# A change to a kernel

A Trainium2 kernel in Tile. Each change is traced through the code before it is run; then its result is given, and at the end why.

## The reference

~~~python
import numpy as np
import jax
import jax.numpy as jnp
def _softmax(x, axis=-1):
    return jax.nn.softmax(x, axis=axis)
def _gelu(x):
    return jax.nn.gelu(x, approximate=True)
def _silu(x):
    return jax.nn.silu(x)
def _sigmoid(x):
    return jax.nn.sigmoid(x)
def _layernorm(x, axis=-1, eps=1e-05):
    m = jnp.mean(x, axis=axis, keepdims=True)
    v = jnp.var(x, axis=axis, keepdims=True)
    return (x - m) / jnp.sqrt(v + eps)
def _scatter_add(tgt, idx, src, axis=0):
    return tgt.at[idx].add(src)
def _segment_sum(src, seg, n):
    return jax.ops.segment_sum(src, seg, n)
kernel_name = 'mk_cond_resid_d1_seqx_r2_4806c4'
def setup_inputs(seed: int=0):
    np.random.seed(seed)
    _w = jnp.asarray
    def _rec_inputs():
        import jax
        import jax.numpy as jnp
        _rk = jax.random.key(seed)
        x = 0.000341 + 1 * jax.random.normal(jax.random.fold_in(_rk, 1), (4, 1024, 512), jnp.float32)
        _lenS = 1024 - jax.random.randint(jax.random.fold_in(_rk, 7), (4,), 0, max(1, 1024 // 4) + 1, jnp.int32)
        _lenS2 = 1024 - jax.random.randint(jax.random.fold_in(_rk, 8), (4,), 0, max(1, 1024 // 4) + 1, jnp.int32)
        cond_512 = -0.003599 + 1.01223 * jax.random.normal(jax.random.fold_in(_rk, 11), (4, 256), jnp.float32)
        return (x, cond_512)
    x, cond_512 = _rec_inputs()
    def _L0_cond_setup():
        import jax, jax.numpy as jnp
        import numpy as np
        B, L, D = (8, 1024, 512)
        key = jax.random.key(seed)
        k0, k1, k2, k3 = jax.random.split(key, 4)
        hidden0 = jax.random.normal(k0, (B, D // 2), dtype=jnp.float32)
        hidden1 = jax.random.normal(k1, (B, D // 2), dtype=jnp.float32)
        x = jax.random.normal(k2, (B, L, D), dtype=jnp.float32)
        W = jax.random.normal(k3, (3 * D, D), dtype=jnp.float32) * (1.0 / np.sqrt(3 * D))
        b = jnp.zeros((D,), dtype=jnp.float32)
        return {'hidden0': hidden0, 'hidden1': hidden1, 'x': x, 'W': W, 'b': b}
    _L0_cond_all = _L0_cond_setup()
    _L0_cond_in = {k: v for k, v in _L0_cond_all.items() if k in ('W', 'b')}
    del _L0_cond_all
    return {'x': x, 'cond_512': cond_512, 'L0_cond_W': _L0_cond_in['W'], 'L0_cond_b': _L0_cond_in['b']}
def reference(x, cond_512, L0_cond_W, L0_cond_b):
    import jax
    import jax.numpy as jnp
    def _L0_cond_ref(hidden0, hidden1, x, W, b):
        import jax, jax.numpy as jnp
        import numpy as np
        B, L, D = (8, 1024, 512)
        hidden = jnp.concatenate([hidden0, hidden1], axis=-1)
        x_mean = jnp.mean(x, axis=1, keepdims=True)
        ones_L = jnp.ones((1, L, 1), dtype=x.dtype)
        fused = jnp.concatenate([x, x_mean * ones_L, hidden[:, None, :] * ones_L], axis=-1)
        relation = jax.nn.relu(jnp.einsum('bld,do->blo', fused, W) + b)
        return relation
    x = x + _L0_cond_ref(cond_512, cond_512, x, L0_cond_W, L0_cond_b)
    return x
_drawn_inputs = setup_inputs
def setup_inputs(seed=0):
    import zlib
    import numpy as np
    out = dict(_drawn_inputs(seed))
    spreads = {'L0_cond_b': (0.0, 0.1)}
    factors = {}
    for name, (base, spread) in spreads.items():
        noise = np.random.default_rng([zlib.crc32(name.encode()), seed]).standard_normal(out[name].shape)
        drawn = base * np.exp(spread * noise) if base else spread * noise
        out[name] = jnp.asarray(drawn.astype(out[name].dtype))
    for name, factor in factors.items():
        out[name] = (out[name] * factor).astype(out[name].dtype)
    return out
~~~

## The kernel

This version passes the check below.

~~~python
from contextlib import ExitStack
import concourse.bass as bass
import concourse.tile as tile
from concourse import mybir
from concourse.masks import make_identity
from concourse._compat import with_exitstack
F32 = mybir.dt.float32
F32R = mybir.dt.float32r
BF16 = mybir.dt.bfloat16
AF = mybir.ActivationFunctionType
ALU = mybir.AluOpType
AX = mybir.AxisListType
PSUM = bass.MemoryType.PSUM
N_WARM = 9
class Plan:
    HANDOVER = 0.2
    PATIENCE = 0.1
    def __init__(self, engines):
        self.free = dict.fromkeys(engines, 0.0)
        self.todo, self.done, self.log = {}, {}, []
    def add(self, key, costs, deps, due, emit, later=0.0):
        assert key not in self.todo, key
        self.todo[key] = (costs, list(deps), due, emit, later)
    def latest_starts(self):
        due = {key: v[2] for key, v in self.todo.items()}
        followers = {key: 0 for key in self.todo}
        for _, deps, _, _, _ in self.todo.values():
            for d in deps:
                if d in followers:
                    followers[d] += 1
        ready = [key for key, n in followers.items() if not n]
        start = {}
        while ready:
            key = ready.pop()
            costs, deps, _, _, _ = self.todo[key]
            start[key] = due[key] - min(costs.values())
            for d in deps:
                if d in due:
                    same = self.todo[d][0].keys() == costs.keys()
                    due[d] = min(due[d], start[key] - (0 if same else self.HANDOVER + self.todo[d][4]))
                    followers[d] -= 1
                    if not followers[d]:
                        ready.append(d)
        return start
    def run(self):
        latest = self.latest_starts()
        assert len(latest) == len(self.todo)
        while self.todo:
            could = []
            for key, (costs, deps, _, _, _) in self.todo.items():
                if not all(d in self.done for d in deps):
                    continue
                options = []
                for engine, cost in costs.items():
                    start = self.free[engine]
                    for d in deps:
                        end, later, by = self.done[d]
                        if by != engine:
                            end += later + self.HANDOVER
                        start = max(start, end)
                    options.append((start + cost, start, engine, cost))
                _, start, engine, cost = min(options)
                could.append((start, latest[key], key, engine, cost))
            assert could, list(self.todo.items())[:8]
            first = min(could, key=lambda t: t[:2])
            start, _, key, engine, cost = min(
                (t for t in could if t[3] == first[3] and t[0] <= first[0] + self.PATIENCE),
                key=lambda t: (t[1], t[0]),
            )
            _, _, _, emit, later = self.todo.pop(key)
            self.log.append((start, engine, key, start - self.free[engine]))
            self.free[engine] = start + cost
            self.done[key] = (start + cost, later, engine)
            emit(engine)
@with_exitstack
def kernel_body(
    ctx: ExitStack,
    tc: tile.TileContext,
    x: bass.AP,
    cond: bass.AP,
    W: bass.AP,
    b: bass.AP,
    out: bass.AP,
):
    nc = tc.nc
    B, L, D = x.shape
    H = cond.shape[1]
    P = 128
    Q = 32
    NQ = P // Q
    J = D // P
    KH = H // P
    NK = L // P
    NT = B * NK
    G = 4
    S_BUFS = 15
    O_BANKS = 5
    Z_BUFS = 3
    X_BUFS = 4
    O_BUFS = 12
    FIRST = 7.3
    NEVER = 1000.0
    TURN_PE = (0, 1, 2, 3)
    SINGLY = 2
    KEEP = 4
    LO_POOL = {(r, u, j) for r in (1, 2) for u in (0, 1) for j in (1, 3)}
    N_FILL = 4
    const = ctx.enter_context(tc.tile_pool(name="const", bufs=1))
    xpool = ctx.enter_context(tc.tile_pool(name="xpool", bufs=X_BUFS))
    zpool = ctx.enter_context(tc.tile_pool(name="zpool", bufs=Z_BUFS))
    spool = ctx.enter_context(tc.tile_pool(name="spool", bufs=S_BUFS))
    small = ctx.enter_context(tc.tile_pool(name="small", bufs=2))
    opool = ctx.enter_context(tc.tile_pool(name="opool", bufs=O_BUFS))
    ps_o = ctx.enter_context(tc.tile_pool(name="ps_o", bufs=O_BANKS, space=PSUM))
    ps_x = ctx.enter_context(tc.tile_pool(name="ps_x", bufs=2, space=PSUM))
    ps_b = ctx.enter_context(tc.tile_pool(name="ps_b", bufs=1, space=PSUM))
    ctx.enter_context(tc.manual_schedule())
    plan = Plan(["pe", "dve", "act", "pool", "sp"])
    nc_of = {"pe": nc.tensor, "dve": nc.vector, "act": nc.scalar, "pool": nc.gpsimd}
    xv = x.rearrange("r (k p) d -> r p k d", p=P)
    ov = out.rearrange("r (k p) d -> r p k d", p=P)
    zv = x.rearrange("r (n t) (i d) -> r i t n d", t=Q, i=NQ)
    Wv = W.rearrange("(s p j) o -> s p j o", p=P, j=J)
    warm = const.tile([P, 512], BF16, name="warm")
    nc.vector.memset(warm, 0.0)
    ones = const.tile([P, 1], F32, name="ones")
    nc.vector.memset(ones, 1.0)
    table_warm = const.tile([P, 1], F32, name="table_warm")
    nc.scalar.activation(table_warm, ones, AF.Relu)
    ident = const.tile([P, P], F32, name="ident")
    make_identity(nc, ident)
    pw = ps_b.tile([P, 512], F32, tag="b", name="pw")
    for _ in range(N_WARM):
        nc.tensor.matmul(pw, lhsT=warm[:, :P], rhs=warm, start=True, stop=True)
    c_sb = const.tile([B, H], F32, name="c_sb")
    nc.scalar.dma_start(out=c_sb, in_=cond)
    b_sb = const.tile([P, D], F32, name="b_sb")
    nc.gpsimd.memset(b_sb, 0.0)
    nc.scalar.dma_start(out=b_sb[0:1, :], in_=b.rearrange("(o d) -> o d", o=1))
    mean32 = const.tile([P, P], F32, name="mean32")
    nc.gpsimd.memset(mean32, 1.0 / L)
    mean = const.tile([P, P], F32R, name="mean")
    nc.gpsimd.tensor_copy(mean, mean32)
    units = [(0, 0, 1), (0, 1, 1), (0, 2, 2), (0, 4, 4)]
    units += [(r, k, G) for r in range(1, B) for k in range(0, NK, G)]
    unit_of = {(r, k0 + i): u for u, (r, k0, n) in enumerate(units) for i in range(n)}
    last_tile = [r * NK + k0 + n - 1 for r, k0, n in units]
    units_of_row = [[u for u, v in enumerate(units) if v[0] == r] for r in range(B)]
    by_z = [u for u in range(len(units)) if u not in TURN_PE]
    pieces = []
    for u, (r, k0, n) in enumerate(units):
        pieces += [(u, tuple(range(J)))] if n == 1 else [(u, (j,)) for j in range(J)]
    piece_of = {(u, j): c for c, (u, js) in enumerate(pieces) for j in js}
    by_pool = {c for c, (u, js) in enumerate(pieces)
               if (units[u][0], units_of_row[units[u][0]].index(u), js[0]) in LO_POOL}
    first_piece = [min(c for (u, _), c in piece_of.items() if units[u][0] == r) for r in range(B)]
    xs, zs = {}, {}
    w_x = xpool.tile([P, J, D], F32, tag="x", name="w_x")
    w_mean = const.tile([P, J, D], F32, name="w_mean")
    def load_x(g, i=0, n=G):
        r, k = divmod(g * G, NK)
        if g not in xs:
            xs[g] = xpool.tile([P, G, D], F32, tag="x", name=f"x{g}")
        nc.sync.dma_start(out=xs[g][:, i : i + n], in_=xv[r, :, k + i : k + i + n, :])
    def x_tile(t):
        return xs[t // G][:, t % G, :]
    def x_here(t):
        return ("x", t // G, t % G) if t < 2 else ("x", 0, 2) if t < G else ("x", t // G)
    def load_z(u, i):
        r, k0, n = units[u]
        if not i:
            zs[u] = zpool.tile([P, G * NQ, P], F32, tag="z", name=f"z{u}")
        i = (0, 2, 1, 3)[i]
        nc.sync.dma_start(
            out=zs[u][i * Q : (i + 1) * Q, : n * NQ],
            in_=zv[r, i, :, k0 * NQ : (k0 + n) * NQ, :],
        )
    SP = 0.72
    SPZ = 1.3
    def load_w(j):
        nc.sync.dma_start(out=w_x[:, j, :], in_=Wv[0, :, j])
    for key, at, load in (
        (("x", 0, 0), 2.7, lambda: load_x(0, 0, 1)),
        (("w", 0), 4.1, lambda: load_w(0)),
        (("x", 0, 1), 4.2, lambda: load_x(0, 1, 1)),
        (("w", 1), 5.2, lambda: load_w(1)),
        (("w", 2), 5.9, lambda: load_w(2)),
        (("w", 3), 6.6, lambda: load_w(3)),
        (("x", 0, 2), 8.1, lambda: load_x(0, 2, 2)),
        (("x", 1), 11.0, lambda: load_x(1)),
    ):
        load()
        plan.done[key] = (at, 2.0, "sp")
    w_cond = xpool.tile([P, 2, KH, D], F32, tag="x", name="w_cond")
    nc.sync.dma_start(
        out=w_cond, in_=W[2 * D : 3 * D].rearrange("(s h p) o -> p s h o", p=P, h=KH)
    )
    plan.done["cond"] = (13.6, 2.0, "sp")
    nc.sync.dma_start(out=w_mean, in_=Wv[1])
    plan.done["w_mean"] = (16.2, 2.0, "sp")
    plan.free["sp"] = 16.2
    for n, u in enumerate(by_z):
        for i in range(NQ):
            deps = [("turn", c) for c in range(len(pieces)) if n >= Z_BUFS and pieces[c][0] == by_z[n - Z_BUFS]]
            plan.add(("z", u, i), {"sp": SPZ}, deps, NEVER,
                     lambda e, u=u, i=i: load_z(u, i), later=3.0)
    last = NT // G - 1
    plan.add(("x", last), {"sp": 2 * SP}, [("w_lo", j) for j in range(J)], NEVER,
             lambda e: load_x(last, 2, 2), later=3.0)
    w_hi = const.tile([P, J, D], F32R, name="w_hi")
    w_lo = const.tile([P, J, D], F32R, name="w_lo")
    for j in range(J):
        plan.add(("w_hi", j), {"act": 0.62}, [("w", j)], NEVER,
                 lambda e, j=j: nc.scalar.activation(w_hi[:, j, :], w_x[:, j, :], AF.Copy))
        plan.add(("w_lo", j), {"dve": 0.69}, [("w_hi", j)], NEVER,
                 lambda e, j=j: nc_of[e].tensor_tensor(
                     w_lo[:, j, :], w_x[:, j, :], w_hi[:, j, :].bitcast(F32), ALU.subtract))
    def made(t, j):
        return [("part", t, i, n) for i in range(j + 1) for n in range(3)] if t < SINGLY else [("product", t, j)]
    NS = 4
    sums = const.tile([P, B, J, NS], F32, name="sums")
    nc.vector.memset(sums, 0.0)
    hi, lo, xT = {}, {}, {}
    def turn(c):
        u, js = pieces[c]
        n = units[u][2]
        if c in by_pool:
            v = xT[c] = small.tile([P, G * P], F32, tag="xT", name=f"xT{c}")
        else:
            v = xT[c] = ps_x.tile([P, G * P], F32, tag="x", name=f"xT{c}")
        if u in TURN_PE:
            for i in range(n):
                x_t = x_tile(last_tile[u] - n + 1 + i).rearrange("p (a j) -> p j a", j=J)
                for m, j in enumerate(js):
                    nc.tensor.transpose(v[:, (m * n + i) * P : (m * n + i + 1) * P], x_t[:, j], ident)
        else:
            nc.vector.transpose(
                v[:, : n * P].rearrange("p (n t) -> p n t", t=Q),
                zs[u].rearrange("p n (a j) -> p n j a", j=J)[:, : n * NQ, js[0], :],
            )
    def fill():
        for _ in range(N_FILL):
            nc.tensor.matmul(pw, lhsT=warm[:, :P], rhs=warm, start=True, stop=True)
    plan.add(("fill",), {"pe": 0.22 * N_FILL}, [("turn", 0)], 5.8, lambda e: fill())
    def split_hi(c):
        u, js = pieces[c]
        r, m = units[u][0], units[u][2] * len(js) * P
        s = units_of_row[r].index(u)
        hi[c] = spool.tile([P, G * P], F32R, tag="hi", name=f"hi{c}")
        lo[c] = spool.tile([P, G * P], F32R, tag="lo", name=f"lo{c}")
        nc.scalar.activation(
            hi[c][:, :m], xT[c][:, :m], AF.Copy,
            accum_out=sums[:, r, js[0], s : s + 1] if len(js) == 1 else None,
        )
    def add_up(c):
        u, js = pieces[c]
        r, n = units[u][0], units[u][2]
        s = units_of_row[r].index(u)
        nc.vector.tensor_reduce(
            sums[:, r, :, s], xT[c].rearrange("p (j t) -> p j t", j=J), AX.X, ALU.add
        )
    def split_lo(e, c):
        u, js = pieces[c]
        m = units[u][2] * len(js) * P
        nc_of[e].tensor_tensor(
            lo[c][:, :m], xT[c][:, :m], hi[c][:, :m].bitcast(F32), ALU.subtract
        )
    for c, (u, js) in enumerate(pieces):
        r, k0, n = units[u]
        deps = ([x_here(t) for t in range(last_tile[u] - n + 1, last_tile[u] + 1)]
                if u in TURN_PE else [("z", u, i) for i in range(NQ)])
        if c:
            deps.append(("turn", c - 1))
        same = [v for v in range(c) if (v in by_pool) == (c in by_pool)]
        if len(same) >= 2:
            deps.append(("lo", same[-2]))
            if len(pieces[same[-2]][1]) > 1:
                deps.append(("sum", same[-2]))
        if r == 1 and c == first_piece[1]:
            deps.append(("term", 0, KH + J - 1))
        w = n * len(js)
        plan.add(("turn", c), {"pe": 0.12 * w} if u in TURN_PE else {"dve": 0.14 + 0.24 * w}, deps,
                 FIRST + 1.3 * c - 1.0 if u in TURN_PE else NEVER,
                 lambda e, c=c: turn(c))
        deps = [("turn", c)]
        if c >= S_BUFS:
            v, js_v = pieces[c - S_BUFS]
            deps += made(last_tile[v], js_v[-1])
        plan.add(("hi", c), {"act": 0.16 + 0.2 * (len(js) == 1) + 0.108 * w}, deps, NEVER,
                 lambda e, c=c: split_hi(c))
        plan.add(("lo", c), {"pool": 1.33} if c in by_pool else {"dve": 0.15 + 0.135 * w},
                 [("hi", c)], NEVER, lambda e, c=c: split_lo(e, c))
        if len(js) > 1:
            plan.add(("sum", c), {"dve": 0.65}, [("lo", c)], NEVER, lambda e, c=c: add_up(c))
    wc = const.tile([P, KH, D], F32, name="wc")
    cT = const.tile([P, KH, B], F32, name="cT")
    bL = const.tile([P, D], F32, name="bL")
    acc, acc_hi, acc_lo, totals, terms, biases = {}, {}, {}, {}, {}, {}
    conds = {}
    def turn_cond():
        nc.vector.tensor_scalar(bL, b_sb, float(L), None, ALU.mult)
        pt = ps_b.tile([P, 512], F32, tag="b", name="pt")
        for h in range(KH):
            nc.tensor.transpose(
                pt[:, h * B : (h + 1) * B], c_sb[:, h * P : (h + 1) * P], ident[:B, :B]
            )
        nc.vector.tensor_scalar(
            cT, pt[:, : KH * B].rearrange("p (h b) -> p h b", h=KH), float(L), None, ALU.mult
        )
    def add_cond(eng, k):
        eng.tensor_tensor(wc[:, k], w_cond[:, 0, k], w_cond[:, 1, k], ALU.add)
    def total(r):
        totals[r] = small.tile([P, J], F32, tag="tot", name=f"tot{r}")
        nc.vector.tensor_reduce(totals[r], sums[:, r], AX.X, ALU.add)
    def begin_acc(r):
        acc[r] = ps_b.tile([P, D], F32, tag="b", name=f"acc{r}")
        nc.scalar.activation(acc[r], conds[r], AF.Copy)
    def mean_term(r, j):
        nc.vector.scalar_tensor_tensor(
            acc[r], w_mean[:, j, :], totals[r][:, j : j + 1], acc[r], ALU.mult, ALU.add
        )
    def weigh(r, k):
        terms[r, k] = small.tile([P, D], F32, tag="term", bufs=3, name=f"term{r}_{k}")
        nc.scalar.activation(terms[r, k], wc[:, k], AF.Copy, scale=cT[:, k, r : r + 1])
    def add_term(r, k):
        if not k:
            conds[r] = small.tile([P, D], F32, tag="cond", bufs=B, name=f"cond{r}")
        nc.gpsimd.tensor_tensor(conds[r], conds[r] if k else bL, terms[r, k], ALU.add)
    def acc_split_hi(r):
        acc_hi[r] = small.tile([P, D], F32R, tag="acc_hi", bufs=1, name=f"acc_hi{r}")
        nc.scalar.activation(acc_hi[r], acc[r], AF.Copy)
    def acc_split_lo(r):
        acc_lo[r] = small.tile([P, D], F32R, tag="acc_lo", bufs=1, name=f"acc_lo{r}")
        nc.vector.tensor_tensor(acc_lo[r], acc[r], acc_hi[r].bitcast(F32), ALU.subtract)
    pbs = {}
    def bias_product(r):
        pbs[r] = ps_b.tile([P, 512], F32, tag="b", name=f"pb{r}")
        for n, v in enumerate((acc_hi[r], acc_lo[r])):
            nc.tensor.matmul(
                pbs[r], lhsT=mean, rhs=v, start=(n == 0), stop=(n == 1)
            )
    def bias_copy(r):
        biases[r] = small.tile([P, D], F32, tag="bias", name=f"bias{r}")
        nc.scalar.activation(biases[r], pbs[r], AF.Copy)
    plan.add(("turn_cond",), {"pe": 0.4}, [("lo", piece_of[2, 0])], FIRST + 5, lambda e: turn_cond())
    for k in range(KH):
        plan.add(("add_cond", k), {"pool": 1.33}, ["cond"], NEVER,
                 lambda e, k=k: add_cond(nc_of[e], k))
    n_term = 0
    for r in range(B):
        deps = [("sum" if len(js) > 1 else "hi", c) for c, (u, js) in enumerate(pieces) if units[u][0] == r]
        plan.add(("total", r), {"dve": 0.17}, deps, NEVER, lambda e, r=r: total(r))
        done = []
        for n in range(KH + J):
            if n < KH:
                deps = [("add_cond", n), ("turn_cond",)]
                if n_term >= 3:
                    deps.append(before[0])
                plan.add(("weigh", r, n), {"act": 0.72}, deps, NEVER,
                         lambda e, r=r, n=n: weigh(r, n))
                plan.add(("term", r, n), {"pool": 1.33}, done + [("weigh", r, n)], NEVER,
                         lambda e, r=r, n=n: add_term(r, n))
                before = (before if n_term else [])[-2:] + [("term", r, n)]
                n_term += 1
            else:
                if n == KH:
                    plan.add(("acc", r), {"act": 0.61}, done + ([("bias", r - 1)] if r else []), NEVER,
                             lambda e, r=r: begin_acc(r))
                    done = [("acc", r)]
                deps = [("total", r), "w_mean"]
                plan.add(("term", r, n), {"dve": 0.76}, done + deps, NEVER,
                         lambda e, r=r, j=n - KH: mean_term(r, j))
            done = [("term", r, n)]
        plan.add(("acc_hi", r), {"act": 0.61}, done, NEVER, lambda e, r=r: acc_split_hi(r))
        plan.add(("acc_lo", r), {"dve": 0.7}, [("acc_hi", r)], NEVER,
                 lambda e, r=r: acc_split_lo(r))
        plan.add(("bias_product", r), {"pe": 0.5}, [("acc_lo", r)], NEVER,
                 lambda e, r=r: bias_product(r))
        plan.add(("bias", r), {"act": 0.61}, [("bias_product", r)], NEVER,
                 lambda e, r=r: bias_copy(r))
    pos, outs, todo = {}, {}, {}
    LAST = NT - 1
    def product(t, j, h=None, parts=(0, 1, 2)):
        r, k = divmod(t, NK)
        u = unit_of[r, k]
        p = piece_of[u, j]
        c = pieces[p][1].index(j) * units[u][2] + k - units[u][1]
        c = slice(c * P, (c + 1) * P)
        key = t if h is None else (t, h)
        d = slice(0, D) if h is None else slice(h * D // 2, (h + 1) * D // 2)
        w = d.stop - d.start
        if key not in pos:
            todo[key] = 3 * J
            pos[key] = ps_o.tile([P, D], F32, tag="po", name=f"po{t}_{h}")
            if h is not None:
                for n, v in enumerate((acc_hi[r], acc_lo[r])):
                    nc.tensor.matmul(
                        pos[key][:, :w], lhsT=mean, rhs=v[:, d], start=(n == 0), stop=False
                    )
        for n in parts:
            v, m = ((hi, w_hi), (hi, w_lo), (lo, w_hi))[n]
            nc.tensor.matmul(
                pos[key][:, :w], lhsT=v[p][:, c], rhs=m[:, j, d],
                start=(h is None and todo[key] == 3 * J),
                stop=(todo[key] == 1),
            )
            todo[key] -= 1
    def o_tile(t):
        if t not in outs:
            outs[t] = opool.tile([P, D], F32, tag="o", name=f"o{t}")
        return outs[t]
    def keep(t):
        nc.scalar.activation(o_tile(t), pos[t], AF.Copy)
    def add_bias(e, t):
        nc_of[e].tensor_tensor(
            o_tile(t), outs[t] if t < KEEP else pos[t], biases[t // NK], ALU.add
        )
    def relu(t):
        nc.scalar.activation(outs[t], outs[t], AF.Relu)
    def add_x(t):
        nc.gpsimd.tensor_tensor(outs[t], outs[t], x_tile(t), ALU.add)
    def load_onto(t):
        r, k = divmod(t, NK)
        nc.gpsimd.dma_start(out=outs[t], in_=xv[r, :, k], accum_op=ALU.add)
    def relu_add_x(t, h=None):
        d = slice(0, D) if h is None else slice(h * D // 2, (h + 1) * D // 2)
        v = outs[t] if h is None else pos[t, h][:, : D // 2]
        nc.vector.scalar_tensor_tensor(
            o_tile(t)[:, d], v, 0.0, x_tile(t)[:, d], ALU.max, ALU.add
        )
    def store(t, h=None):
        r, k = divmod(t, NK)
        d = slice(0, D) if h is None else slice(h * D // 2, (h + 1) * D // 2)
        nc.sync.dma_start(out=ov[r, :, k, d], in_=outs[t][:, d])
    for t in range(NT):
        r, k = divmod(t, NK)
        u = unit_of[r, k]
        for h in (0, 1) if t == LAST else (None,):
            key = (t, h) if h else t
            free = []
            if t >= O_BANKS:
                free.append(("freed", t - O_BANKS))
            if h == 1:
                free.append(("freed", t + 1 - O_BANKS))
            if h == 0:
                free.append(("acc_lo", r))
            for j in range(J):
                c = piece_of[u, j]
                if t < SINGLY:
                    for n in range(3):
                        deps = [("lo" if n == 2 else "hi", c), ("w_lo" if n == 1 else "w_hi", j)]
                        plan.add(("part", t, j, n), {"pe": 0.234}, deps, FIRST + 1.4 * j + 0.7 * t + 0.234 * (n + 1),
                                 lambda e, t=t, j=j, n=n: product(t, j, None, (n,)))
                    continue
                deps = [("hi", c), ("lo", c), ("w_hi", j), ("w_lo", j)]
                if j:
                    deps.append(("product", key, j - 1))
                else:
                    deps += free
                    if h:
                        deps.append(("product", t, J - 1))
                    else:
                        deps += made(t - 1, J - 1)
                plan.add(("product", key, j), {"pe": 0.7 if h is None else 0.36},
                         deps, FIRST + 2.8 * t + (0.7 if h is None else 0.36) * (j + 1) + 1.4 * (h or 0), lambda e, t=t, j=j, h=h: product(t, j, h))
        room = [("stored", t - O_BUFS)] if t >= O_BUFS else []
        if t == LAST:
            for h in (0, 1):
                deps = [("product", (t, h) if h else t, J - 1), x_here(t)] + ([] if h else room)
                plan.add(("finish", t, h), {"dve": 0.42}, deps, NEVER, lambda e, t=t, h=h: relu_add_x(t, h))
                plan.add(("stored", t, h), {"sp": SP}, [("finish", t, h)], FIRST + 2.8 * t + 8,
                         lambda e, t=t, h=h: store(t, h), later=2.0)
            continue
        whole = made(t, J - 1)
        if t < KEEP:
            plan.add(("freed", t), {"act": 0.6}, whole, NEVER, lambda e, t=t: keep(t))
            plan.add(("added", t), {"pool": 1.33}, [("freed", t), ("bias", r)], NEVER, lambda e, t=t: add_bias(e, t))
            plan.add(("relu", t), {"act": 0.63}, [("added", t)], NEVER, lambda e, t=t: relu(t))
            biased = ("relu", t)
        else:
            plan.add(("freed", t), {"dve": 0.7}, whole + [("bias", r)] + room, NEVER,
                     lambda e, t=t: add_bias(e, t))
            biased = ("freed", t)
            if t < NT - 2:
                plan.add(("relu", t), {"act": 0.63}, [("freed", t)], NEVER, lambda e, t=t: relu(t))
                biased = ("relu", t)
        if 2 * G <= t < NT - 2:
            plan.add(("finished", t), {"pool": 0.75}, [biased], NEVER, lambda e, t=t: load_onto(t), later=5.0)
        elif t < NT - 2:
            plan.add(("finished", t), {"pool": 1.33}, [biased, x_here(t)], NEVER,
                     lambda e, t=t: add_x(t))
        else:
            plan.add(("finished", t), {"dve": 0.74}, [biased, x_here(t)], NEVER,
                     lambda e, t=t: relu_add_x(t))
        plan.add(("stored", t), {"sp": SP}, [("finished", t)], min(FIRST + 2.8 * (t + 9), FIRST + 2.8 * NT + 3), lambda e, t=t: store(t), later=2.0)
    plan.run()
    return plan
_INS = ["x", "cond_512", "L0_cond_W", "L0_cond_b"]
_OUTS = [((4, 1024, 512), "float32")]
def kernel(**inputs):
    import numpy as _np
    import concourse.bacc as _bacc
    import concourse.tile as _tile
    from concourse import mybir as _mybir
    from concourse.bass_utils import run_bass_kernel_spmd as _run
    nc = _bacc.Bacc("TRN2", target_bir_lowering=False, num_devices=1)
    arrays, args = {}, []
    for name in _INS:
        a = _np.ascontiguousarray(inputs[name])
        arrays[f"in_{name}_dram"] = a
        args.append(nc.dram_tensor(f"in_{name}_dram", a.shape, _mybir.dt.from_np(a.dtype), kind="ExternalInput").ap())
    for i, (shape, dtype) in enumerate(_OUTS):
        dt = _mybir.dt.from_np(_np.dtype(dtype))
        args.append(nc.dram_tensor(f"out_{i}_dram", shape, dt, kind="ExternalOutput").ap())
    with _tile.TileContext(nc) as tc:
        kernel_body(tc, *args)
    r = _run(nc, [arrays], core_ids=[0])
    return r.results[0]["out_0_dram"]
~~~

## The check

Each version is built for the chip and then run in the instruction-level simulator with its race detector on. The run must end, and the outputs must be finite and agree with the reference within bounds. A version can fail by a data race, a semaphore race, a deadlock, NaN or inf, wrong values, a read of memory that it has not written, or a refusal by the build. The simulator fills memory that was never written with NaN and refuses most reads of bytes that still belong to an earlier tile. Tile gives a tile its slot at its first write; tiles of one tag take their slots in the order in which the code first writes them, while other ready work may be reordered; a deadlock over slots is found when the kernel is built.

## Change 1, to the kernel above

~~~diff
--- before.py
+++ after.py
@@ -92,6 +92,7 @@
     KH = H // P
     NK = L // P
     NT = B * NK
+    N_XT = 2
     G = 4
     S_BUFS = 15
     O_BANKS = 5
@@ -100,10 +101,10 @@
     O_BUFS = 12
     FIRST = 7.3
     NEVER = 1000.0
-    TURN_PE = (0, 1, 2, 3)
+    TURN_PE = (0, 1, 2)
     SINGLY = 2
     KEEP = 4
-    LO_POOL = {(r, u, j) for r in (1, 2) for u in (0, 1) for j in (1, 3)}
+    LO_POOL = {(r, u, j) for r in (0,1, 2) for u in (0, 1, 3) for j in (0, 1, 3)}
     N_FILL = 4
     const = ctx.enter_context(tc.tile_pool(name="const", bufs=1))
     xpool = ctx.enter_context(tc.tile_pool(name="xpool", bufs=X_BUFS))
@@ -187,7 +188,7 @@
         (("w", 2), 5.9, lambda: load_w(2)),
         (("w", 3), 6.6, lambda: load_w(3)),
         (("x", 0, 2), 8.1, lambda: load_x(0, 2, 2)),
-        (("x", 1), 11.0, lambda: load_x(1)),
+        *((("z", by_z[0], i), 9.7 + SPZ * i, lambda i=i: load_z(by_z[0], i)) for i in range(NQ)),
     ):
         load()
         plan.done[key] = (at, 2.0, "sp")
@@ -195,12 +196,12 @@
     nc.sync.dma_start(
         out=w_cond, in_=W[2 * D : 3 * D].rearrange("(s h p) o -> p s h o", p=P, h=KH)
     )
-    plan.done["cond"] = (13.6, 2.0, "sp")
+    plan.done["cond"] = (16.2, 2.0, "sp")
     nc.sync.dma_start(out=w_mean, in_=Wv[1])
-    plan.done["w_mean"] = (16.2, 2.0, "sp")
-    plan.free["sp"] = 16.2
+    plan.done["w_mean"] = (18.8, 2.0, "sp")
+    plan.free["sp"] = 18.8
     for n, u in enumerate(by_z):
-        for i in range(NQ):
+        for i in range(NQ if n else 0):
             deps = [("turn", c) for c in range(len(pieces)) if n >= Z_BUFS and pieces[c][0] == by_z[n - Z_BUFS]]
             plan.add(("z", u, i), {"sp": SPZ}, deps, NEVER,
                      lambda e, u=u, i=i: load_z(u, i), later=3.0)
@@ -225,7 +226,7 @@
         u, js = pieces[c]
         n = units[u][2]
         if c in by_pool:
-            v = xT[c] = small.tile([P, G * P], F32, tag="xT", name=f"xT{c}")
+            v = xT[c] = small.tile([P, G * P], F32, tag="xT", bufs=2, name=f"xT{c}")
         else:
             v = xT[c] = ps_x.tile([P, G * P], F32, tag="x", name=f"xT{c}")
         if u in TURN_PE:
@@ -272,10 +273,10 @@
         if c:
             deps.append(("turn", c - 1))
         same = [v for v in range(c) if (v in by_pool) == (c in by_pool)]
-        if len(same) >= 2:
-            deps.append(("lo", same[-2]))
-            if len(pieces[same[-2]][1]) > 1:
-                deps.append(("sum", same[-2]))
+        if len(same) >= (N_XT if c in by_pool else 2):
+            deps.append(("lo", same[-N_XT if c in by_pool else -2]))
+            if len(pieces[same[-N_XT if c in by_pool else -2]][1]) > 1:
+                deps.append(("sum", same[-N_XT if c in by_pool else -2]))
         if r == 1 and c == first_piece[1]:
             deps.append(("term", 0, KH + J - 1))
         w = n * len(js)
@@ -484,7 +485,7 @@
             if t < NT - 2:
                 plan.add(("relu", t), {"act": 0.63}, [("freed", t)], NEVER, lambda e, t=t: relu(t))
                 biased = ("relu", t)
-        if 2 * G <= t < NT - 2:
+        if G <= t < NT - 2:
             plan.add(("finished", t), {"pool": 0.75}, [biased], NEVER, lambda e, t=t: load_onto(t), later=5.0)
         elif t < NT - 2:
             plan.add(("finished", t), {"pool": 1.33}, [biased, x_here(t)], NEVER,
~~~

### Trace

1. The hunks, in order.
- `N_XT = 2` is a new constant.
- `TURN_PE` drops unit 3. `LO_POOL` grows to r in (0,1,2), u in (0,1,3), j in (0,1,3), which alters `by_pool`.
- The early load of x group 1 becomes four `load_z(by_z[0], i)` calls, touching zpool tag z instead of xpool tag x.
- The times for `cond`, `w_mean` and sp move to 16.2, 18.8 and 18.8.
- The z loop plans nothing for n=0.
- The SBUF tag `xT` gets an explicit `bufs=2`.
- The turn dependencies use `N_XT`.
- `load_onto` now begins at t=4 instead of t=8.

2. Names and keys. `by_z` is computed after `TURN_PE`, so it is [3,4,5,6,7,8,9]. `load_z` and `SPZ = 1.3` are both defined before the load tuple uses them. The lambda binds `i=i`, and the loop calls it at once. `load_z(3, 0)` creates `zs[3]`, then i=1,2,3 fill the other quadrants through the (0,2,1,3) permutation. Unit 3 is (0,4,4), so the source is `zv[0, i, :, 16:32, :]`, shape 32 x 16 x 128, and the destination is `zs[3][i*32:(i+1)*32, :16]`, the same shape. The four keys ("z",3,i) go into `plan.done`, and `range(NQ if n else 0)` prevents a duplicate. Nothing is missing here.

3. Does anything still need ("x",1)? `x_here(t)` gives it for t=4..7. The turn dependencies use `x_here` only for units in `TURN_PE`, now tiles 0, 1, 2 and 3. The finish of t=4..7 now takes the branch `if G <= t < NT - 2:`, whose dependency is `[biased]` alone, and `load_onto` reads DRAM through `xv`. `x_tile` is called for t=0..3 and 30, 31 only, so `xs[1]` is never needed. xpool now holds w_x, x0, w_cond and x7: four tiles over four slots.

4. The accumulating DMA for t=4..7. It is issued from gpsimd, the queue that the Trainium skill's DMA page requires for accumulation. Its destination `outs[t]` was written by relu on ScalarE, and Tile orders that pair. Tiles 4..7 go through `add_bias` on DVE into `o_tile(t)` first, so the bytes are written. This closes.

5. The pieces, by hand. Units 0 and 1 have n=1, so each yields one piece with js=(0,1,2,3): c=0 and c=1. Unit 2 gives c=2..5, unit 3 gives c=6..9, unit 4 gives c=10..13, and so on. `by_pool` tests (row, index of the unit in its row, js[0]):
- c=0: (0,0,0), and the new set has r=0, u=0, j=0, so it is in.
- c=1: (0,1,0), in.
- c=2..5: index 2, which is not in (0,1,3), so out.
- c=6,7,9: (0,3,0), (0,3,1), (0,3,3), in. c=8 has j=2, so out.
- c=10,11,13 are in, and likewise 14,15,17, 18,19,21 and 22,23,25. Row 3 is out.

Before the change no row-0 piece was in the set, so every pool piece belonged to a unit turned by DVE. Pieces 0 and 1 are now both pool pieces and units in `TURN_PE`.

6. What does `turn(0)` do with that combination? The first branch runs, `if c in by_pool: v = xT[c] = small.tile([P, G * P], F32, tag="xT", bufs=2, ...)`. `small` is `tc.tile_pool(name="small", bufs=2)`, with no `space`, hence SBUF. Then `if u in TURN_PE:` holds for u=0, with n=1. For m=0..3 it issues `nc.tensor.transpose(v[:, m*128:(m+1)*128], x_t[:, j], ident)`. The output operand is an SBUF tile. The Trainium skill's PSUM page says the PE has no SBUF write port and its one output path is PSUM, and a transpose is a matmul with transpose mode. The operand is therefore not legal for the engine. Nothing between the two branches diverts it: the destination is chosen by `by_pool` alone and the engine by `TURN_PE` alone. `turn(1)` does the same.

7. Could the planner stop before it reaches this? `latest_starts` needs an acyclic graph. The turns form a chain. For c=1, same=[0], so there is no slot dependency. For c=2, same is empty. For c=6, same=[0,1], so it depends on ("lo",0) and ("sum",0). For c=7, same=[0,1,6], so it depends on ("lo",1) and ("sum",1). For c=9 it is lo 6, and for c=10 it is lo 7. c=10 also has ("term",0,5), which rests on the row-0 sums and hi pieces c=0..9, all turned earlier. `turn_cond` depends on ("lo",2), where c=2 is a plain DVE piece. All dependencies point backwards, so there is no cycle. ("turn",0) depends only on ("x",0,0), which is in `done` at 2.7, so it is among the first things the planner emits, at about 4.9.

8. The later uses of the pool pieces. `split_hi` reads SBUF on ScalarE, `add_up` reduces it on DVE, and `split_lo` on Pool has both inputs and its output in SBUF, so Pool never touches PSUM. Those operands are legal. The DVE transpose for c=6 reads `zs[3]` with 32x32 blocks, the form units 4 to 9 already take. c=8 writes a ps_x tile from DVE in fp32, a 4-byte element, which is allowed.

9. Slots and space. `bufs=2` equals the pool's default, so `xT` does not grow, and zpool keeps three slots. The z tiles for units 3, 4 and 5 take the three zpool slots, and unit 6 (n=3) waits on the turns of unit 3. `N_XT` is 2, so the rewritten dependency lines equal the old ones. No space fault and no slot cycle appears.

10. Weighing. The loads, the planner graph and the accumulating DMA all close. The one fault is certain on every schedule and lies in the first planned PE instruction: a TensorE transpose with an SBUF destination for pieces 0 and 1. It is an operand rule, met while instructions are being built, ahead of any simulation. The forecast is that the build refuses the kernel.

Verdict before the run: the build refuses it (chance of passing: 2 in 100).

### Result

The version was refused by the build.

~~~text
AssertionError: assertion failed: out_space == MemoryType::PSUM
  line 497, in kernel_body: plan.run()
  line 74, in run: emit(engine)
  line 285, in <lambda>: lambda e, c=c: turn(c))
  line 236, in turn: nc.tensor.transpose(v[:, (m * n + i) * P : (m * n + i + 1) * P], x_t[:, j], ident)
~~~

## Trying a fix

Step 6 found this. The assertion `out_space == MemoryType::PSUM` comes from `nc.tensor.transpose` in `turn`, line 236, reached through `plan.run()`: for pieces 0 and 1, `by_pool` picks the SBUF tile while `TURN_PE` picks TensorE. The repair makes `by_pool` leave out pieces that TensorE turns.

~~~diff
--- before.py
+++ after.py
@@ -154,5 +154,5 @@
     piece_of = {(u, j): c for c, (u, js) in enumerate(pieces) for j in js}
     by_pool = {c for c, (u, js) in enumerate(pieces)
-               if (units[u][0], units_of_row[units[u][0]].index(u), js[0]) in LO_POOL}
+               if u not in TURN_PE and (units[u][0], units_of_row[units[u][0]].index(u), js[0]) in LO_POOL}
     first_piece = [min(c for (u, _), c in piece_of.items() if units[u][0] == r) for r in range(B)]
     xs, zs = {}, {}
~~~

Pieces 0 and 1 return to `ps_x`, with `split_lo` on DVE, so every TensorE transpose writes PSUM and Pool reads none of it. Pieces 6, 7 and 9 stay on Pool with two `xT` slots, and piece 9 waits for `lo` 6. No allocation grows. The remaining risk is the planner's new order: the two `bias` slots rely on row 0's additions being emitted before the bias of row 2. That order looks likely to hold. Chance of passing: 82 in 100.

The patched version passed the check.

The passing run confirms the cause and, together with the patch, the rest of the change; no hunk was tested alone, and the patched version was not run on a chip. The patch cures the fault by the choice of tile, not by ordering. It gives up only the Pool subtraction and SBUF `xT` tile of pieces 0 and 1. Leaving (0, 0, 0) and (0, 1, 0) out of `LO_POOL` would select the same pieces.

## Why change 1 failed

A TensorE transpose is a matmul in transpose mode, so its output must be in PSUM; the Trainium skill's PSUM page gives that path as the PE's only one. `turn` enforces nothing of this itself. In the passing kernel `LO_POOL` named only pieces of units 4 to 7, all outside `TURN_PE`, and that disjointness protected the two branches.

On a chip. The build refuses this version, so no program exists and nothing reaches a chip.

The trace in hindsight. Step 6 decided it, resting on step 5's list of pieces, and the first result confirmed it. Step 7's start time for ("turn", 0) recounts as 2.7 + 2.0 + 0.2 = 4.9. The failing version stopped in the build, so its early z loads, its missing x group 1 and its accumulating DMAs for tiles 4 to 7 were not simulated there. The patched version keeps all of these and passed, which supports the closings of steps 2, 3 and 4, and those of steps 8 and 9 for the pieces still on Pool. What step 8 says of SBUF `xT` tiles for pieces 0 and 1 stays untested. Step 7 calls piece 2 a plain DVE piece, which is false of its turn: unit 2 is in `TURN_PE`, so TensorE turns it and only its `split_lo` runs on DVE; the dependency of `turn_cond` stands. Step 7's dependency lists describe the failing version: in the patched one, piece 2 waits for `lo` and `sum` of piece 0, and pieces 6 and 7 have no slot dependency.

To carry over. When a change widens a set that picks a tile's memory space while another set picks the engine that writes it, list the members common to both sets and check that engine's legal output memory for each. Here a TensorE transpose must write PSUM.
